# A change to a kernel

A Trainium2 kernel in Tile for eight cores. Each change is traced through the code before it is run; then its result is given, and at the end why.

## The inputs

From the reference program:

~~~python
kernel_name = 'mk_macaron_d1_jaxref_r8_f296b4'
~~~

The reference program's inputs, by name, type and shape, before any split over the cores:

~~~text
L0_attn_x: bfloat16 [4, 512, 128]
L0_attn_wq: bfloat16 [128, 16, 64]
L0_attn_bq: bfloat16 [16, 64]
L0_attn_wk: bfloat16 [128, 16, 64]
L0_attn_bk: bfloat16 [16, 64]
L0_attn_wv: bfloat16 [128, 16, 64]
L0_attn_bv: bfloat16 [16, 64]
L0_attn_wo: bfloat16 [16, 64, 128]
L0_attn_bo: bfloat16 [128]
L0_ffn_gate_w: bfloat16 [128, 8]
L0_ffn_gate_b: bfloat16 [8]
L0_ffn_w1: bfloat16 [8, 128, 512]
L0_ffn_b1: bfloat16 [8, 512]
L0_ffn_w2: bfloat16 [8, 512, 128]
L0_ffn_b2: bfloat16 [8, 128]
L0_ffn_ln_g: bfloat16 [128]
L0_ffn_ln_b: bfloat16 [128]
~~~

## The kernel

This version passes the check below.

~~~python
import concourse.bass as bass
from concourse import mybir
from concourse.libnrt import get_dma_mask_from_physical, logical_to_physical_core_id
AF = mybir.ActivationFunctionType
OP = mybir.AluOpType
BF = mybir.dt.bfloat16
F32 = mybir.dt.float32
ET = mybir.EngineType
EPS_LN = 1e-5
EPS_Z = 1e-6
TEMP = 0.9
NE = 8
def input_shard_spec():
    return {"L0_attn_x": ("core_a", ("core_b", "hbm"), None), "L0_attn_wo": (("core_b", "hbm"), None, None)}
def _route(arm, rank):
    lg = arm.logical
    node = arm.node_id_4
    me = logical_to_physical_core_id(lg, node, trn_type="TRN2")
    dst = logical_to_physical_core_id(lg - lg % 8 + rank, node, trn_type="TRN2")
    mask = get_dma_mask_from_physical(me, dst)
    return dict(pid=dst % 8, routing_id=arm.pa.rid, dma_engine_mask=mask), bin(mask).count("1")
def kernel(tc, ins, outs):
    nc = tc.nc
    V, S, G, T = nc.vector, nc.scalar, nc.gpsimd, nc.tensor
    out = outs[0]
    ins = {k: v[tuple(slice(None) for _ in v.shape)] for k, v in ins.items()}
    nosync = mybir.DependencyInfo(mybir.DependencyClass.NoSync, mybir.DependencyReason.DATA)
    def behind(i, after):
        tc.add_manual_dep(i.ins, after.ins.name, nosync, reason="issue order")
    with (
        tc.sbuf_pool(name="const", bufs=1) as cp,
        tc.sbuf_pool(name="work", bufs=4) as wp,
        tc.sbuf_pool(name="small", bufs=6) as sp,
        tc.psum_pool(name="big", bufs=4) as pbig,
        tc.psum_pool(name="py", bufs=2) as py,
        tc.psum_pool(name="pf", bufs=1) as pf,
        tc.psum_pool(name="pm", bufs=1) as pm,
    ):
        def row_bc(ap, n, p=128):
            return ap.rearrange("(o d) -> o d", o=1).to_broadcast([p, n])
        def ctile(shape, dt, name):
            return cp.tile(shape, dt, name=name)
        x0 = ctile([128, 2, 128], BF, "x0")
        w1s = ctile([128, NE, 512], BF, "w1s")
        w1 = ctile([128, NE, 512], BF, "w1")
        w2 = ctile([128, NE, 4, 128], BF, "w2")
        gwb = ctile([128, 8], BF, "gwb")
        g0b = ctile([128, 8], BF, "g0b")
        b2sb = ctile([8, 128], BF, "b2sb")
        lng_b = ctile([128, 128], BF, "lng_b")
        lnb_b = ctile([128, 128], BF, "lnb_b")
        bo_b = ctile([128, 128], BF, "bo_b")
        bq_r = ctile([64, 128], BF, "bq_r")
        mone = ctile([128, 1], F32, "mone")
        bkv = ctile([128, 512], BF, "bkv")
        wk = ctile([128, 1024], BF, "wk")
        wv = ctile([128, 1024], BF, "wv")
        wq = ctile([128, 1024], BF, "wq")
        wo = ctile([128, 2, 128], BF, "wo")
        wtile = ctile([128, 512], BF, "wtile")
        idf = ctile([128, 128], F32, "idf")
        idb = ctile([128, 128], BF, "idb")
        mt = ctile([128, 128], BF, "mt")
        mhalf = ctile([128, 1], F32, "mhalf")
        xn = ctile([128, 4, 128], F32, "xn")
        ones = ctile([128, 128], BF, "ones")
        dum = ctile([128, 1], F32, "dum")
        gw = ctile([128, 8], F32, "gw")
        gp = ctile([128, 128], F32, "gp")
        lnb_h = ctile([128, 128], F32, "lnb_h")
        ind = ctile([64, 4, 128], BF, "ind")
        selz = ctile([16, 8, 2, 64], BF, "selz")
        ksb = ctile([128, 2, 8, 16], BF, "ksb")
        kvp = ctile([128, 2, 4, 136], BF, "kvp")
        kvr = ctile([128, 2, 4, 136], BF, "kvr")
        kv2 = ctile([128, 2, 2, 128], F32, "kv2")
        kvs = ctile([128, 2, 128], BF, "kvs")
        w2s = ctile([128, 2, 2, 128], BF, "w2s")
        gath = ctile([128, 2, 8, 128], BF, "gath")
        x1 = ctile([128, 2, 128], F32, "x1")
        x2 = ctile([128, 2, 128], F32, "x2")
        x1b = ctile([128, 2, 128], F32, "x1b")
        xo = ctile([128, 2, 128], BF, "xo")
        xaT = ctile([128, 2, 128], BF, "xaT")
        km = ctile([128, 2, 1024], BF, "km")
        vv = ctile([128, 2, 1024], BF, "vv")
        qm = ctile([128, 2, 8, 128], BF, "qm")
        qz = ctile([128, 2, 8, 128], BF, "qz")
        W2 = ctile([128, 2, 8, 128], BF, "W2")
        late = [G.memset(bkv[:], 1.0), G.memset(bq_r[:], 1.0)]
        P = nc.sync
        def ld_w1(e):
            P.dma_start(out=w1s[:, e:e + 2], in_=ins["L0_ffn_w1"][e:e + 2].rearrange("e d f -> d e f"))
        def ld_w2(e):
            P.dma_start(out=w2[:, e:e + 2], in_=ins["L0_ffn_w2"][e:e + 2].rearrange("e (p j) d -> p e j d", j=4))
        P.dma_start(out=x0[:], in_=ins["L0_attn_x"].rearrange("b p d -> p b d"))
        ld_w1(0)
        P.dma_start(out=w1[127:128], in_=ins["L0_ffn_b1"].rearrange("(o e) f -> o e f", o=1))
        ld_w1(2)
        ld_w2(0)
        ld_w1(4)
        ld_w2(2)
        ld_w1(6)
        ld_w2(4)
        P.dma_start(out=b2sb[:], in_=ins["L0_ffn_b2"])
        ld_w2(6)
        P.dma_start(out=lng_b[:], in_=row_bc(ins["L0_ffn_ln_g"], 128))
        P.dma_start(out=lnb_b[:], in_=row_bc(ins["L0_ffn_ln_b"], 128))
        P.dma_start(out=wk[:], in_=ins["L0_attn_wk"].rearrange("f h d -> f (h d)"))
        P.dma_start(out=bkv[0:33:32], in_=ins["L0_attn_bk"].rearrange("(a h) d -> a (h d)", a=2))
        P.dma_start(out=bkv[64:97:32], in_=ins["L0_attn_bv"].rearrange("(a h) d -> a (h d)", a=2))
        P.dma_start(out=wv[:], in_=ins["L0_attn_wv"].rearrange("f h d -> f (h d)"))
        P.dma_start(out=bo_b[:], in_=row_bc(ins["L0_attn_bo"], 128))
        P.dma_start(out=wq[:], in_=ins["L0_attn_wq"].rearrange("f h d -> f (h d)"))
        bq_f = ins["L0_attn_bq"].rearrange("(c t) d -> c (t d)", t=2)
        P.dma_start(out=bq_r[0:4, :], in_=bq_f[0:4])
        P.dma_start(out=bq_r[32:36, :], in_=bq_f[4:8])
        P.dma_start(out=wo[:], in_=ins["L0_attn_wo"].rearrange("(c t) m f -> (t m) c f", t=2))
        class Blk:
            pass
        last_pow = [None]
        def rstd(mv):
            ve = sp.tile([128, 1], F32, name="ve")
            V.tensor_scalar(ve[:], mv[:, 1:2], EPS_LN, None, op0=OP.add)
            r = sp.tile([128, 1], F32, name="rstd")
            last_pow[0] = G.tensor_tensor(r[:], ve[:], mhalf[:], op=OP.pow)
            return r
        def stats(xap):
            st = sp.tile([128, 6], F32, name="st")
            V.bn_stats(st[:], xap)
            mv = sp.tile([128, 2], F32, name="mv")
            V.bn_aggr(mv[:], st[:])
            return mv, rstd(mv)
        def prep(e, act):
            ps = pbig.tile([128, 512], F32, name="big")
            T.matmul(ps[:], mt[:], w1s[:, e, :], start=True, stop=True)
            if act:
                S.copy(w1[0:127, e], ps[0:127])
            else:
                V.tensor_copy(w1[0:127, e], ps[0:127])
        def normed(k, i, xb, mv, r):
            V.tensor_scalar(xn[:, i, 0:127], xb[:, 0:127], mv[:, 0:1], r[:], op0=OP.subtract, op1=OP.mult)
            k.tp = pm.tile([128, 128], F32, name="m")
            T.transpose(k.tp[:], xn[:, i], idf[:])
            k.xT = wp.tile([128, 128], BF, name="xT")
            V.tensor_copy(k.xT[:], k.tp[:])
            k.xTf = wp.tile([128, 128], F32, name="xTf")
            S.copy(k.xTf[:], k.tp[:])
        def gates(k):
            lg = pm.tile([128, 8], F32, name="m")
            T.matmul(lg[:], k.xTf[:], gw[:], start=True, stop=True)
            yield
            u = sp.tile([128, 8], F32, name="u")
            V.tensor_copy(u[:], lg[:])
            yield
            mx = sp.tile([128, 8], F32, name="mx")
            V.max(mx[:], u[:])
            yield
            a = sp.tile([128, 8], F32, name="a")
            V.scalar_tensor_tensor(a[:], u[:], mx[:, 0:1], u[:], op0=OP.subtract, op1=OP.add)
            yield
            w = sp.tile([128, 8], F32, name="w")
            V.tensor_scalar(w[:], a[:], mx[:, 1:2], None, op0=OP.subtract)
            th = sp.tile([128, 8], F32, name="th")
            S.activation(th[:], w[:], AF.Tanh, scale=0.5 / TEMP)
            yield
            kh = sp.tile([128, 8], F32, name="kh")
            V.tensor_scalar(kh[:], u[:], mx[:, 1:2], 0.5, op0=OP.is_ge, op1=OP.mult)
            yield
            k.p = sp.tile([128, 8], F32, name="p")
            V.scalar_tensor_tensor(k.p[:], th[:], 1.0, kh[:], op0=OP.add, op1=OP.mult)
            k.acc = wp.tile([128, 128], F32, name="acc")
            yield
        def gates2(ka, kb):
            bc = lambda ap: ap.to_broadcast([128, 2, 8])
            lg = pm.tile([128, 2, 8], F32, name="m")
            for i, k in enumerate((ka, kb)):
                T.matmul(lg[:, i], k.xTf[:], gw[:], start=True, stop=True, skip_group_check=True)
            u = sp.tile([128, 2, 8], F32, name="u2")
            V.tensor_copy(u[:], lg[:])
            yield
            mx = sp.tile([128, 2, 8], F32, name="mx2")
            for i in range(2):
                V.max(mx[:, i], u[:, i])
            t2 = sp.tile([128, 2, 8], F32, name="t2")
            V.tensor_tensor(t2[:], u[:], bc(mx[:, :, 1:2]), op=OP.subtract)
            t1 = sp.tile([128, 2, 8], F32, name="t1")
            V.tensor_tensor(t1[:], u[:], bc(mx[:, :, 0:1]), op=OP.subtract)
            w = sp.tile([128, 2, 8], F32, name="w2")
            V.tensor_tensor(w[:], t1[:], t2[:], op=OP.add)
            th = sp.tile([128, 2, 8], F32, name="th2")
            S.activation(th[:], w[:], AF.Tanh, scale=0.5 / TEMP)
            kh = sp.tile([128, 2, 8], F32, name="kh2")
            V.tensor_scalar(kh[:], t2[:], 0.0, 0.5, op0=OP.is_ge, op1=OP.mult)
            yield
            p = sp.tile([128, 2, 8], F32, name="p2")
            V.scalar_tensor_tensor(p[:], th[:], 1.0, kh[:], op0=OP.add, op1=OP.mult)
            for i, k in enumerate((ka, kb)):
                k.p = p[:, i]
                k.acc = wp.tile([128, 128], F32, name="acc")
            yield
        def up(k, e):
            k.h = getattr(k, "h", {})
            hps = pbig.tile([128, 4, 128], F32, name="big")
            for j in range(4):
                T.matmul(hps[:, j], w1[:, e, :].rearrange("d (p j) -> d j p", j=4)[:, j, :], k.xT[:], start=True, stop=True, skip_group_check=True)
            k.h[e] = wp.tile([128, 4, 128], BF, name="hT")
            return S.activation(k.h[e][:], hps[:], AF.Gelu)
        def down(k, e, first):
            y = py.tile([128, 128], F32, name="y")
            for j in range(4):
                T.matmul(y[:], k.h[e][:, j], w2[:, e, j], start=(j == 0), stop=(j == 3))
            if first:
                V.tensor_scalar(k.acc[:], y[:], k.p[:, e:e + 1], None, op0=OP.mult)
            else:
                V.scalar_tensor_tensor(k.acc[:], y[:], k.p[:, e:e + 1], k.acc[:], op0=OP.mult, op1=OP.add)
        def pT(k):
            ptp = pm.tile([8, 128], F32, name="m")
            T.transpose(ptp[:], k.p[:], idf[:])
            k.pT = sp.tile([8, 128], BF, name="pT")
            V.tensor_copy(k.pT[:], ptp[:])
        def bias2(k):
            yb = py.tile([128, 128], F32, name="y")
            T.matmul(yb[:], k.pT[:], b2sb[:], start=True, stop=True)
            V.tensor_tensor(k.acc[:], yb[:], k.acc[:], op=OP.add)
        def finish(k, xres, dst):
            xb2 = wp.tile([128, 128], F32, name="xb2")
            G.tensor_tensor(xb2[:], xres, lnb_h[:], op=OP.add)
            st = sp.tile([128, 6], F32, name="st")
            V.bn_stats(st[:], k.acc[:])
            yield
            mv = sp.tile([128, 2], F32, name="mv")
            V.bn_aggr(mv[:], st[:])
            yield
            r = rstd(mv)
            t = wp.tile([128, 128], F32, name="t")
            V.scalar_tensor_tensor(t[:], k.acc[:], mv[:, 0:1], gp[:], op0=OP.subtract, op1=OP.mult)
            yield
            V.scalar_tensor_tensor(dst, t[:], r[:], xb2[:], op0=OP.mult, op1=OP.add)
            yield
        def ln2(b):
            st = sp.tile([128, 6], F32, name="st")
            V.bn_stats(st[:], x1[:, b])
            G.tensor_tensor(x1b[:, b], x1[:, b], bo_b[:], op=OP.add)
            yield
            mv = sp.tile([128, 2], F32, name="mv")
            V.bn_aggr(mv[:], st[:])
            yield
            r = rstd(mv)
            yield
            xnb = wp.tile([128, 128], BF, name="xnb")
            V.tensor_scalar(xnb[:], x1[:, b], mv[:, 0:1], r[:], op0=OP.subtract, op1=OP.mult)
            yield
            tp = pm.tile([128, 128], BF, name="m")
            T.transpose(tp[:], xnb[:], idb[:])
            yield
            V.tensor_copy(xaT[:, b], tp[:])
            yield
        def chain1(k, b):
            yield from finish(k, x0[:, b], x1[:, b])
            yield from ln2(b)
        def exps(ps):
            e = wp.tile([128, 512], BF, name="e")
            S.activation(e[:], ps, AF.Exp, bias=mone[:])
            return e
        def phi(dst, ps, e):
            V.scalar_tensor_tensor(dst, e[:], 1.0, ps, op0=OP.min, op1=OP.max)
        def kvbias(gs):
            pss = []
            for g in gs:
                ps = pbig.tile([128, 512], F32, name="big")
                pss.append(ps)
                n = 2 if g < 2 else 1
                T.matmul(ps[:], ones[32 * g:32 * g + n, :], bkv[32 * g:32 * g + n, :], start=True, stop=False, tile_position=(32 * g, 0), skip_group_check=True)
            return pss
        def kvmain(b, gs, pss):
            for ps, g in zip(pss, gs):
                h = slice((g % 2) * 512, (g % 2) * 512 + 512)
                T.matmul(ps[:], xaT[:, b], (wk, wv)[g // 2][:, h], start=False, stop=True, skip_group_check=True)
        def qbias():
            pss = []
            for h in range(2):
                ps = pbig.tile([128, 4, 128], F32, name="big")
                pss.append(ps)
                T.matmul(ps[:], bq_r[32 * h:32 * h + 5, :], ind[32 * h:32 * h + 5], start=True, stop=False, tile_position=(32 * h, 0), skip_group_check=True)
            return pss
        def qmain(b, pss):
            for h in range(2):
                for c in range(4 * h, 4 * h + 4):
                    T.matmul(pss[h][:, c % 4], wq[:, c * 128:(c + 1) * 128], xaT[:, b], start=False, stop=True, skip_group_check=True)
            return [ps[:].rearrange("p c t -> p (c t)") for ps in pss]
        def qdst(b, h):
            return qm[:, b, 4 * h:4 * h + 4].rearrange("p c t -> p (c t)")
        def half(h):
            return slice(512 * h, 512 * h + 512)
        def kvacc(b):
            kvps = [py.tile([128, 4, 128], F32, name="y") for h in range(2)]
            for c in range(8):
                s = slice(c * 128, (c + 1) * 128)
                T.matmul(kvps[c // 4][:, c % 4], vv[:, b, s], km[:, b, s], start=True, stop=True, skip_group_check=True)
            ksp = pm.tile([128, 8], F32, name="m")
            for c in range(8):
                T.matmul(ksp[:, c:c + 1], km[:, b, c * 128:(c + 1) * 128], ones[:, 0:1], start=True, stop=True, skip_group_check=True)
            for h in range(2):
                for t in range(2):
                    r = slice(64 * t, 64 * t + 64)
                    S.copy(kvp[r, b, 2 * h:2 * h + 2, 0:128].rearrange("p q (c d) -> p q c d", c=2), kvps[h][r, :, 64 * t:64 * t + 64].rearrange("p (q c) d -> p q c d", q=2))
            V.tensor_copy(kvp[:, b, :, 128:136], ksp[:].unsqueeze(1).to_broadcast([128, 4, 8]))
        def kvsend(cc, b):
            for arm in tc.SwitchCoreId([ET.Pool], n=256):
                rank = arm.logical % 8
                tot = 0
                for d in (1, 2, 3, 0):
                    q = (rank + d) % 4
                    rt, n = _route(arm, rank // 4 * 4 + q)
                    tot += n
                    cc.remote_dma(kvr[:, b, rank % 4], kvp[:, b, q], remote_sem=cc.sems[b], **rt)
                cc.wait_inc(cc.sems[b], tot, acquire=[kvr[:, b]])
        def ksums(b):
            for t in range(2):
                r = slice(64 * t, 64 * t + 64)
                with nc.allow_low_precision("bf16 matmul operand"):
                    V.tensor_reduce(ksb[r, b].rearrange("p c h -> p (c h)")[:, t:127 + t:18], kvr[r, b, :, 128:136].rearrange("p s c -> p c s"), axis=mybir.AxisListType.X, op=OP.add)
        def kvsum(b):
            V.tensor_tensor(kv2[:, b], kvr[:, b, 0:2, 0:128], kvr[:, b, 2:4, 0:128], op=OP.add)
            V.tensor_tensor(kvs[:, b], kv2[:, b, 0], kv2[:, b, 1], op=OP.add)
        def w2mm(b):
            w2p = pm.tile([128, 2, 128], F32, name="m")
            for c in range(2):
                for t in range(2):
                    r = slice(64 * t, 64 * t + 64)
                    T.matmul(w2p[r, c], kvs[r, b, 64 * c:64 * c + 64], wo[r, c], start=True, stop=True, tile_position=(64 * t, 64 * t), skip_group_check=True)
            S.copy(w2s[:, b], w2p[:])
        def w2send(cc, b):
            for arm in tc.SwitchCoreId([ET.Pool], n=256):
                rank = arm.logical % 8
                tot = 0
                for d in (1, 2, 3, 0):
                    rt, n = _route(arm, rank // 4 * 4 + (rank + d) % 4)
                    tot += n
                    cc.remote_dma(W2[:, b, 2 * (rank % 4):2 * (rank % 4) + 2], w2s[:, b], remote_sem=cc.sems[4 + b], **rt)
                cc.wait_inc(cc.sems[4 + b], tot, acquire=[W2[:, b]])
        def zfac(b):
            den = pf.tile([128, 16], F32, name="f") if b else pm.tile([128, 16], F32, name="m")
            for c in range(8):
                T.matmul(den[:], qm[:, b, c], ksb[:, b, c], start=(c == 0), stop=(c == 7))
            yield
            de = sp.tile([128, 16], F32, name="de")
            V.tensor_scalar(de[:], den[:], EPS_Z, None, op0=OP.add)
            z = sp.tile([128, 16], F32, name="z")
            V.reciprocal(z[:], de[:])
            zp = pf.tile([16, 128], F32, name="f") if b else pm.tile([16, 128], F32, name="m")
            T.transpose(zp[:], z[:], idf[:])
            yield
            zT = sp.tile([16, 128], BF, name="zT")
            V.tensor_copy(zT[:], zp[:])
            zrs = []
            for h in range(2):
                if b == 1 and h == 1:
                    yield
                zr = pf.tile([128, 4, 128], F32, name="f") if b else pbig.tile([128, 4, 128], F32, name="big")
                for c in range(4 * h, 4 * h + 4):
                    T.matmul(zr[:, c % 4], selz[:, c].rearrange("p t d -> p (t d)"), zT[:], start=True, stop=True, skip_group_check=True)
                zrs.append(zr)
                if b == 1:
                    V.tensor_tensor(qz[:, b, 4 * h:4 * h + 4], qm[:, b, 4 * h:4 * h + 4], zrs[h][:], op=OP.mult)
            yield
            if b == 0:
                for h in range(2):
                    V.tensor_tensor(qz[:, b, 4 * h:4 * h + 4], qm[:, b, 4 * h:4 * h + 4], zrs[h][:], op=OP.mult)
                    yield
        def attn_out(b):
            at = py.tile([128, 128], F32, name="y")
            for c in range(8):
                T.matmul(at[:], qz[:, b, c], W2[:, b, c], start=(c == 0), stop=(c == 7))
            V.tensor_tensor(x2[:, b], at[:], x1b[:, b], op=OP.add)
        def run(g):
            for _ in g:
                pass
        def fill(n):
            ps = pf.tile([128, 512], F32, name="f")
            for _ in range(n):
                T.matmul(ps[:], wtile[:, 0:128], wtile[:], start=True, stop=True, skip_group_check=True)
        def step(g, n=1):
            for _ in range(n):
                next(g, None)
        with tc.manual_schedule(engines={ET.DVE, ET.Activation, ET.PE}):
            V.memset(idf[:], 0.0)
            i0 = G.affine_select(out=idf[:], in_=idf[:], pattern=[[-1, 128]], compare_op=OP.not_equal, fill=1.0, base=0, channel_multiplier=1)
            V.memset(wtile[:], 0.0)
            V.memset(dum[:], 0.0)
            S.activation(dum[:], dum[:], AF.Gelu)
            V.memset(mhalf[:], -0.5)
            V.memset(xn[:, :, 127:128], 1.0)
            V.memset(ones[:], 1.0)
            V.memset(g0b[:], 0.0)
            V.memset(mone[:], -1.0)
            V.tensor_copy(idb[:], idf[:])
            i1 = G.affine_select(out=mt[:], in_=idb[:], pattern=[[0, 128]], compare_op=OP.not_equal, fill=-1.0, base=-127, channel_multiplier=1)
            behind(G.dma_start(out=gwb[0:127], in_=ins["L0_ffn_gate_w"][0:127, :]), i0)
            behind(G.dma_start(out=g0b[0:127], in_=ins["L0_ffn_gate_w"][127:128, :].to_broadcast([127, 8])), i0)
            behind(G.dma_start(out=gwb[127:128], in_=ins["L0_ffn_gate_b"].rearrange("(o e) -> o e", o=1)), i0)
            V.memset(gath[:], 0.0)
            with tc.collective(replica_groups=[list(range(8))], shared_outs=[kvr[:], W2[:], gath[:]], sems=6) as cc:
                fill(6)
                kA, kB = Blk(), Blk()
                mA, rA = stats(x0[:, 0])
                mB, rB = stats(x0[:, 1])
                for m in late:
                    behind(m, last_pow[0])
                behind(G.memset(selz[:], 1.0), last_pow[0])
                G.affine_select(out=selz[:], in_=selz[:], pattern=[[-2, 8], [-1, 2], [0, 64]], compare_op=OP.is_equal, fill=0.0, base=0, channel_multiplier=1)
                behind(G.memset(ksb[:], 0.0), last_pow[0])
                behind(G.memset(ind[:], 1.0), last_pow[0])
                for g in (0, 32):
                    G.affine_select(out=ind[g:g + 4], in_=ind[g:g + 4], pattern=[[-1, 4], [0, 128]], compare_op=OP.is_equal, fill=0.0, base=0, channel_multiplier=1)
                prep(0, True)
                prep(1, True)
                V.tensor_tensor(gw[:], gwb[:], g0b[:], op=OP.subtract)
                fill(1)
                normed(kA, 0, x0[:, 0], mA, rA)
                prep(2, True)
                normed(kB, 1, x0[:, 1], mB, rB)
                prep(3, False)
                gAB = gates2(kA, kB)
                chA, chB = chain1(kA, 0), chain1(kB, 1)
                seq = [(kA, 0), (kA, 1), (kB, 0), (kA, 2), (kB, 1)] + [(kA, e) for e in range(3, 8)] + [(kB, e) for e in range(2, 8)]
                def ffn(seq, hooks):
                    done = set()
                    LA = 2
                    for i in range(len(seq) + LA):
                        if i < len(seq):
                            up(*seq[i])
                        for f in hooks.get(i, ()):
                            f()
                        if i >= LA:
                            k, e = seq[i - LA]
                            down(k, e, id(k) not in done)
                            done.add(id(k))
                def consts():
                    V.tensor_scalar(gp[:], lng_b[:], 0.5, None, op0=OP.mult)
                    V.tensor_scalar(lnb_h[:], lnb_b[:], 0.5, None, op0=OP.mult)
                hooks = {}
                def hook(i, *fs):
                    hooks.setdefault(i, []).extend(fs)
                hook(0, lambda: step(gAB))
                hook(1, lambda: step(gAB), lambda: prep(4, False))
                hook(2, lambda: step(gAB), lambda: prep(5, False))
                hook(4, lambda: prep(6, False))
                hook(5, lambda: prep(7, False))
                hook(7, lambda: consts())
                hook(8, lambda: pT(kA), lambda: pT(kB))
                hook(10, lambda: bias2(kA))
                hook(12, lambda: step(chA))
                hook(13, lambda: step(chA, 2))
                hook(14, lambda: bias2(kB))
                hook(15, lambda: step(chA, 2))
                hook(16, lambda: step(chA, 2))
                kvA = []
                hook(17, lambda: kvA.extend(kvbias((0, 1))))
                ffn(seq, hooks)
                kvA += kvbias((2, 3))
                step(chA, 2)
                step(chB)
                step(chA)
                kvmain(0, (0, 1, 2, 3), kvA)
                eka = [exps(kvA[h][:]) for h in range(2)]
                for h in range(2):
                    S.copy(vv[:, 0, half(h)], kvA[2 + h][:])
                step(chB, 4)
                phi(km[:, 0, half(0)], kvA[0][:], eka[0])
                step(chB, 2)
                phi(km[:, 0, half(1)], kvA[1][:], eka[1])
                fill(2)
                qa = qmain(0, qbias())
                eqa = [exps(qa[h]) for h in range(2)]
                step(chB)
                kvacc(0)
                kvsend(cc, 0)
                kb = kvbias((0, 1))
                step(chB)
                phi(qdst(0, 0), qa[0], eqa[0])
                step(chB)
                kvmain(1, (0, 1), kb)
                ekb = [exps(kb[h][:]) for h in range(2)]
                phi(qdst(0, 1), qa[1], eqa[1])
                vb = kvbias((2, 3))
                kvmain(1, (2, 3), vb)
                ksums(0)
                kvsum(0)
                zA = zfac(0)
                step(zA)
                w2mm(0)
                w2send(cc, 0)
                for h in range(2):
                    S.copy(vv[:, 1, half(h)], vb[h][:])
                fill(1)
                step(zA)
                phi(km[:, 1, half(0)], kb[0][:], ekb[0])
                step(zA)
                phi(km[:, 1, half(1)], kb[1][:], ekb[1])
                kvacc(1)
                kvsend(cc, 1)
                step(zA, 2)
                qb = qmain(1, qbias())
                eqb = [exps(qb[h]) for h in range(2)]
                fill(1)
                attn_out(0)
                phi(qdst(1, 0), qb[0], eqb[0])
                kA, kB = Blk(), Blk()
                mA, rA = stats(x2[:, 0])
                phi(qdst(1, 1), qb[1], eqb[1])
                ksums(1)
                zB = zfac(1)
                fill(2)
                step(zB)
                normed(kA, 2, x2[:, 0], mA, rA)
                kvsum(1)
                w2mm(1)
                w2send(cc, 1)
                gA = gates(kA)
                fA, fB = finish(kA, x2[:, 0], xo[:, 0]), finish(kB, x2[:, 1], xo[:, 1])
                def store(b):
                    for arm in tc.SwitchCoreId([ET.Pool], n=256):
                        rank = arm.logical % 8
                        rt, n = _route(arm, 0)
                        cc.remote_dma(gath[:, b, rank], xo[:, b], remote_sem=cc.sems[2 + b], **rt)
                        if b == 1 and rank == 0:
                            tot = 0
                            me = logical_to_physical_core_id(arm.logical, arm.node_id_4, trn_type="TRN2")
                            for s in range(8):
                                src = logical_to_physical_core_id(arm.logical + s, arm.node_id_4, trn_type="TRN2")
                                tot += bin(get_dma_mask_from_physical(src, me)).count("1")
                            for i in range(2):
                                cc.wait_inc(cc.sems[2 + i], tot, acquire=[gath[:, i]])
                hooks = {}
                def frontB():
                    kB.mv, kB.r = stats(x2[:, 1])
                hook(1, lambda: step(gA, 2), lambda: step(zB))
                hook(2, lambda: run(gA), lambda: step(zB), lambda: pT(kA))
                hook(3, lambda: step(zB, 2))
                hook(4, lambda: attn_out(1), lambda: bias2(kA))
                hook(5, lambda: frontB())
                hook(6, lambda: normed(kB, 3, x2[:, 1], kB.mv, kB.r))
                hook(7, lambda: run(gB2()))
                hook(10, lambda: step(fA))
                hook(11, lambda: step(fA, 2))
                hook(12, lambda: pT(kB))
                hook(13, lambda: step(fA), lambda: store(0))
                hook(14, lambda: bias2(kB))
                def gB2():
                    return gates(kB)
                seq = [(kA, e) for e in range(8)] + [(kB, e) for e in range(8)]
                ffn(seq, hooks)
                run(fB)
                store(1)
        o = out.rearrange("b (q p) d -> b p q d", q=4)
        for b in range(2):
            for a in range(2):
                (nc.sync, nc.scalar)[a].dma_start(out=o[2 * a + b], in_=gath[:, b, 4 * a:4 * a + 4])
~~~

## The check

Each version is built for the chip and then run in the instruction-level simulator with its race detector on. The run must end, and the outputs must be finite and agree with the reference within bounds. A version can fail by a data race, a semaphore race, a deadlock, NaN or inf, wrong values, a read of memory that it has not written, or a refusal by the build. The simulator fills memory that was never written with NaN and refuses most reads of bytes that still belong to an earlier tile. Tile gives a tile its slot at its first write; tiles of one tag take their slots in the order in which the code first writes them, while other ready work may be reordered; a deadlock over slots is found when the kernel is built.

## Change 1, to the kernel above

~~~diff
--- before.py
+++ after.py
@@ -45,7 +45,7 @@
         w1 = ctile([128, NE, 512], BF, "w1")
         w2 = ctile([128, NE, 4, 128], BF, "w2")
         gwb = ctile([128, 8], BF, "gwb")
-        g0b = ctile([128, 8], BF, "g0b")
+        gbt = ctile([128, 8], BF, "gbt")
         b2sb = ctile([8, 128], BF, "b2sb")
         lng_b = ctile([128, 128], BF, "lng_b")
         lnb_b = ctile([128, 128], BF, "lnb_b")
@@ -220,7 +220,7 @@
             k.pT = sp.tile([8, 128], BF, name="pT")
             V.tensor_copy(k.pT[:], ptp[:])
         def bias2(k):
-            yb = py.tile([128, 128], F32, name="y")
+            yb = pf.tile([128, 128], F32, name="f")
             T.matmul(yb[:], k.pT[:], b2sb[:], start=True, stop=True)
             V.tensor_tensor(k.acc[:], yb[:], k.acc[:], op=OP.add)
         def finish(k, xres, dst):
@@ -393,13 +393,13 @@
             V.memset(mhalf[:], -0.5)
             V.memset(xn[:, :, 127:128], 1.0)
             V.memset(ones[:], 1.0)
-            V.memset(g0b[:], 0.0)
+            V.memset(gbt[:], 0.0)
             V.memset(mone[:], -1.0)
             V.tensor_copy(idb[:], idf[:])
             i1 = G.affine_select(out=mt[:], in_=idb[:], pattern=[[0, 128]], compare_op=OP.not_equal, fill=-1.0, base=-127, channel_multiplier=1)
-            behind(G.dma_start(out=gwb[0:127], in_=ins["L0_ffn_gate_w"][0:127, :]), i0)
-            behind(G.dma_start(out=g0b[0:127], in_=ins["L0_ffn_gate_w"][127:128, :].to_broadcast([127, 8])), i0)
-            behind(G.dma_start(out=gwb[127:128], in_=ins["L0_ffn_gate_b"].rearrange("(o e) -> o e", o=1)), i0)
+            V.memset(mt[:, 127:128], 0.0)
+            behind(G.dma_start(out=gwb[:], in_=ins["L0_ffn_gate_w"]), i0)
+            behind(G.dma_start(out=gbt[127:128], in_=ins["L0_ffn_gate_b"].rearrange("(o e) -> o e", o=1)), i0)
             V.memset(gath[:], 0.0)
             with tc.collective(replica_groups=[list(range(8))], shared_outs=[kvr[:], W2[:], gath[:]], sems=6) as cc:
                 fill(6)
@@ -416,12 +416,15 @@
                     G.affine_select(out=ind[g:g + 4], in_=ind[g:g + 4], pattern=[[-1, 4], [0, 128]], compare_op=OP.is_equal, fill=0.0, base=0, channel_multiplier=1)
                 prep(0, True)
                 prep(1, True)
-                V.tensor_tensor(gw[:], gwb[:], g0b[:], op=OP.subtract)
                 fill(1)
                 normed(kA, 0, x0[:, 0], mA, rA)
                 prep(2, True)
                 normed(kB, 1, x0[:, 1], mB, rB)
                 prep(3, False)
+                gps = pm.tile([128, 8], F32, name="m")
+                T.matmul(gps[:], mt[:], gwb[:], start=True, stop=False)
+                T.matmul(gps[:], idb[96:128], gbt[96:128], start=False, stop=True, tile_position=(96, 0))
+                V.tensor_copy(gw[:], gps[:])
                 gAB = gates2(kA, kB)
                 chA, chB = chain1(kA, 0), chain1(kB, 1)
                 seq = [(kA, 0), (kA, 1), (kB, 0), (kA, 2), (kB, 1)] + [(kA, e) for e in range(3, 8)] + [(kB, e) for e in range(2, 8)]
@@ -478,6 +481,7 @@
                 kvacc(0)
                 kvsend(cc, 0)
                 kb = kvbias((0, 1))
+                fill(2)
                 step(chB)
                 phi(qdst(0, 0), qa[0], eqa[0])
                 step(chB)
@@ -486,6 +490,7 @@
                 phi(qdst(0, 1), qa[1], eqa[1])
                 vb = kvbias((2, 3))
                 kvmain(1, (2, 3), vb)
+                fill(2)
                 ksums(0)
                 kvsum(0)
                 zA = zfac(0)
@@ -497,6 +502,7 @@
                 fill(1)
                 step(zA)
                 phi(km[:, 1, half(0)], kb[0][:], ekb[0])
+                fill(2)
                 step(zA)
                 phi(km[:, 1, half(1)], kb[1][:], ekb[1])
                 kvacc(1)
@@ -504,20 +510,20 @@
                 step(zA, 2)
                 qb = qmain(1, qbias())
                 eqb = [exps(qb[h]) for h in range(2)]
-                fill(1)
+                fill(3)
                 attn_out(0)
                 phi(qdst(1, 0), qb[0], eqb[0])
+                ksums(1)
+                kvsum(1)
+                phi(qdst(1, 1), qb[1], eqb[1])
+                w2mm(1)
+                w2send(cc, 1)
                 kA, kB = Blk(), Blk()
                 mA, rA = stats(x2[:, 0])
-                phi(qdst(1, 1), qb[1], eqb[1])
-                ksums(1)
                 zB = zfac(1)
-                fill(2)
+                fill(4)
                 step(zB)
                 normed(kA, 2, x2[:, 0], mA, rA)
-                kvsum(1)
-                w2mm(1)
-                w2send(cc, 1)
                 gA = gates(kA)
                 fA, fB = finish(kA, x2[:, 0], xo[:, 0]), finish(kB, x2[:, 1], xo[:, 1])
                 def store(b):
@@ -536,11 +542,12 @@
                 hooks = {}
                 def frontB():
                     kB.mv, kB.r = stats(x2[:, 1])
-                hook(1, lambda: step(gA, 2), lambda: step(zB))
-                hook(2, lambda: run(gA), lambda: step(zB), lambda: pT(kA))
-                hook(3, lambda: step(zB, 2))
-                hook(4, lambda: attn_out(1), lambda: bias2(kA))
-                hook(5, lambda: frontB())
+                hook(0, lambda: step(zB))
+                hook(1, lambda: step(gA, 3), lambda: step(zB), lambda: run(gA))
+                hook(2, lambda: step(zB, 2))
+                hook(3, lambda: attn_out(1), lambda: frontB())
+                hook(4, lambda: pT(kA))
+                hook(5, lambda: bias2(kA))
                 hook(6, lambda: normed(kB, 3, x2[:, 1], kB.mv, kB.r))
                 hook(7, lambda: run(gB2()))
                 hook(10, lambda: step(fA))
~~~

### Trace

1. The diff in order.
 - `g0b` becomes `gbt`, same [128, 8] bf16.
 - `bias2` takes its PSUM tile from `pf`, tag "f", instead of `py`, tag "y".
 - `gbt` is zeroed. Column 127 of `mt` is zeroed by V after `i1`. `gwb` is loaded whole, and the gate bias goes to row 127 of `gbt`.
 - The V subtraction that formed `gw` goes. Two matmuls into `gps` (`pm`, tag "m") and a copy form it after `prep(3, False)`.
 - `fill` calls (tag "f") are added or lengthened.
 - `ksums(1)`, `kvsum(1)`, `w2mm(1)` and `w2send(cc, 1)` move ahead of `stats(x2[:, 0])` and `zfac(1)`.
 - The second `ffn` gets new hooks for `zB`, `gA`, `attn_out(1)`, `frontB`, `pT` and `bias2`.

2. Does `gw` keep its value? `mt` comes from `idb`, with predicate p − 127 ≠ 0 and fill −1, so it is the identity with row 127 all −1. After the memset column 127 is 0, [127,127] included. A matmul computes lhsT.T @ rhs. For m = 0 the result is gwb[0] − gwb[127]; for m = 64, gwb[64] − gwb[127]; for m = 127, 0. The second matmul adds the sum over k = 96..127 of idb[k, m]·gbt[k]: zero for m < 96, gbt[m] = 0 for 96..126, and the bias for 127. The old code gave gwb[m] − w[127], and bias − 0 in row 127. The values match, with bf16 terms summed in fp32.

3. Does zeroing the column hurt `prep`? Its matmul with `mt` now gives 0 in output row 127, but only `ps[0:127]` is copied to `w1[0:127, e]`. Row 127 of `w1` comes from the b1 DMA. No reader sees the altered row.

4. Who writes the new bytes before the first read? `gwb[:]` is written by one DMA over all 128 rows; the old code sliced 0:127 and 127:128 from the same source, and the contraction has 128 rows. `gbt` is memset whole, then row 127 is overwritten by DMA; Tile orders that write after write, and orders the matmul after both. `idb` is written by `V.tensor_copy(idb[:], idf[:])`. The `mt` memset follows `i1` by a tracked dependency, and the first `prep` follows the memset.

5. Can the DVE wait for `i1` hang? The DVE queue holds the `idb` copy, then the memset that waits on Pool's `i1`, which needs only `idb`. The first `pow` on Pool needs `stats`, later on DVE; `late` and the other memsets sit behind that `pow`. `i1` needs none of it, so no cycle forms.

6. Are the two `gps` matmuls legal? The second has K = 32 at partition 96 for both operands, M = 128, output from partition 0, and tile_position (96, 0), which agrees with those start partitions. The output is 8 fp32 columns in one bank. The first has `start=True` and clears the bits in all four quadrants; the second accumulates on the same 8 columns. Could the row tile collide with the full-array matmul before it? The PSUM page warns of different row tiles of one tiling mode writing one bank × quadrant at once. Here the full matmul occupies every row group, 96 included, so the small one shares row groups rather than running beside it on disjoint ones, and the Trainium skill's TensorE page has matmuls start and complete in program order. The kernel's own bias-then-main pairs mix a row tile and a full matmul in one bank, though in the opposite order and less closely spaced. A small doubt stays.

7. The `pm` slot (bufs=1) around `gps`: first writes run tp A, tp B, `gps`, `lg` of `gates2`. tp B is read by the `xT` and `xTf` copies, both issued in `normed(kB…)`; `gps` is read by the V copy to `gw`, before `gates2` starts in hook 0. Each release precedes the next claim on the manually ordered engines.

8. The `pf` slot (bufs=1) with `bias2`. In the first `ffn`, hooks 10 and 14 are its only users after `fill(1)`; each tile is read at once by its add. In the second half the order is fills, `fill(4)`, then `den`, since the generator body runs only at `step(zB)`. Hook 0 reads `den` and writes `zp`; hook 1 reads `zp`, writes zr half 0 and multiplies it; hook 2's first step does half 1 and the second ends the generator. Hook 5's `bias2(kA)` and hook 14's `bias2(kB)` come after. Steps after the first: 1 + 1 + 2 = 4, as the old 1 + 1 + 2. No tile is claimed before its predecessor's last read is issued.

9. Do added fills disturb open groups? `fill(2)` after `kvbias((0, 1))` lies between the bias matmuls and `kvmain`, but tag "f" has its own bank and `pbig` others (4 + 2 + 1 + 1 = 8 banks). `wtile` is memset early and only read. Fill tiles have no reader, so the next claim waits only on PE work.

10. The moved exchange. `ksums(1)` and `kvsum(1)` read `kvr[:, 1]`, acquired in `kvsend(cc, 1)`, which was issued after `kvacc(1)`, still earlier. DVE order becomes attn_out add, phi half 0, `ksums`, `kvsum`, phi half 1, `stats`. Could that wait close a ring? `kvsend(cc, 1)` needs `kvp[:, 1]` from `kvacc(1)` and copies already issued on every core; `attn_out(0)` needs `w2send(cc, 0)`, issued earlier. `w2send(cc, 1)` needs only `kvs[:, 1]` and `wo`. Nothing it needs waits on the later `stats` pow. Semaphores stay `sems[1]` and `sems[5]`, one use each.

11. `w2mm(1)` claims `pm` before `normed(kA, 2, …)`; `S.copy(w2s[:, b], w2p[:])` frees it and stands before `normed`'s S copy. `ksums(1)` still precedes the `den` matmul that reads `ksb[:, 1]`.

12. New hooks by trip. i = 1: `step(gA, 3)`, then `run(gA)` sets `kA.p` and `kA.acc`. i = 2: the first `down(kA, 0)` reads `p`, set one trip earlier. i = 3: `attn_out(1)` reads `qz[:, 1]`, finished at i = 2, and `W2[:, 1]`, acquired; then `frontB` reads `x2[:, 1]`. i = 4: `pT(kA)`. i = 5: `bias2(kA)` adds to an accumulator begun at i = 2. i = 9 is the last kA down, and `fA` starts at hook 10. `attn_out`'s "y" tile falls between the downs' and is read at once.

13. Weighing: values, first writes, slot order and cross-core waits all close. The riskiest new access is `T.matmul(gps[:], idb[96:128], gbt[96:128], …, tile_position=(96, 0))`; it closes by matching start partitions, shared row groups and program-order matmuls. The forecast is that the version passes.

Verdict before the run: it passes the check (chance of passing: 84 in 100).

### Result

The version passed the check.

## Why change 1 passed

A near version deadlocked:

~~~text
concourse.bass_interp.DeadlockException: Deadlock detected!
Tile f_5926 (needed by I-5927, InstMatmult from kernel.py::383) is waiting for a slot of tag 'f' (without tag= or offset=, a tile's tag is its name) of pool 'pf' (bufs=1); all of that tag's slots are held by f_5917.
If the tiles on a line above must be live at the same time, raise bufs= for their tag or give some of them another tag.
Core 0, ins I-5928, InstMatmult from kernel.py::383 deadlocked waiting for instruction I-5927, InstMatmult from kernel.py::383 to start in instruction I-5928
[cut]
~~~

From that version to this one:

~~~diff
--- before.py
+++ after.py
@@ -522,6 +522,6 @@
                 mA, rA = stats(x2[:, 0])
                 zB = zfac(1)
+                fill(4)
                 step(zB)
-                fill(4)
                 normed(kA, 2, x2[:, 0], mA, rA)
                 gA = gates(kA)
~~~

The place that could break is the one-slot pool `pf`, tag "f", which `fill`, `zfac(1)` and now `bias2` share. In this version `fill(4)` stands before `step(zB)`. A generator's body runs only when stepped, so the fill claims and leaves the slot before `den` is written, and no reader holds a fill tile.

The near version has `step(zB)` first. Then `den` (f_5917: its eight matmuls fill the eight numbers between it and f_5926) holds the slot until `V.tensor_scalar(de[:], den[:], EPS_Z, None, op0=OP.add)`, which is issued only at the next `step(zB)`, in hook 0. Its `fill(4)` asks for f_5926 and I-5927 cannot start; I-5928, the next matmul of the same loop, waits on it.

The message names the slot. The code closes the ring: under `tc.manual_schedule` PE keeps the written order, so the transpose in `normed(kA, 2, …)` stays behind the fill. DVE meets `V.tensor_copy(k.xT[:], k.tp[:])`, which needs that transpose, before the read of `den`. The rule comes from the message and the code: with `bufs=1`, a tile's last read must not be queued behind work that waits for the tile's slot. The later `bias2` claims, in hooks 5 and 14, follow the end of `zB` in hook 2.

The trace in hindsight. The forecast was right. Step 8 decided it: it put the order as "`fill(4)`, then `den`, since the generator body runs only at `step(zB)`", and the near version breaks exactly that order. Recounted, the steps after the first are 1 + 1 + 2 = 4 and end in hook 2, ahead of `bias2(kA)` in hook 5. The last step named the `gps` matmul at `tile_position=(96, 0)` as the riskiest access and not this slot, so its ranking missed the narrower margin. The pass settles step 6's doubt for the checker only: whether the row tile placed directly after a full-array matmul in one bank is safe on a chip is not run.

To carry over. When a `fill` or another claimant of a one-slot PSUM tag moves past a generator step, check that the tile held there has its last read on an engine queue not already waiting for work behind that claim.
